# A change to a kernel

A Trainium2 kernel in raw Bass. Each change is traced through the code before it is run; then its result is given, and at the end why.

## The inputs

From the reference program:

~~~python
kernel_name = 'mk_early_fusion_d1_tok_img512_r4_6033d2'
~~~

The reference program's inputs, by name, type and shape:

~~~text
x: float32 [64, 3, 224, 224]
txt: float32 [64, 128, 128]
L0_tok_W: float32 [128, 2352]
L0_tok_b: float32 [128]
L0_tok_class_token: float32 [1, 128]
L0_tok_pos_embed: float32 [65, 128]
L0_attn_W_qkv: float32 [128, 256]
L0_attn_gn_qkv_scale: float32 [256]
L0_attn_gn_qkv_bias: float32 [256]
L0_attn_rel_emb: float32 [32, 511]
L0_attn_gn_out_scale: float32 [128]
L0_attn_gn_out_bias: float32 [128]
L0_ffn_Wg: float32 [128, 8]
L0_ffn_W1: float32 [8, 128, 512]
L0_ffn_b1: float32 [8, 512]
L0_ffn_W2: float32 [8, 512, 128]
L0_ffn_b2: float32 [8, 128]
~~~

## The kernel

This version passes the check below. Parts that the changes do not touch are left out, as marked.

~~~python
from contextlib import ExitStack
import concourse.bass as bass
from concourse import mybir
F32 = mybir.dt.float32
F32R = mybir.dt.float32r
BF16 = mybir.dt.bfloat16
ACT = mybir.ActivationFunctionType
ALU = mybir.AluOpType
AX = mybir.AxisListType.X
P = 128
B, C_IN, IMG = 64, 3, 224
NP_, PATCH = 8, 28
NPATCH = NP_ * NP_
ROWS = C_IN * PATCH
TXT = 128
L = 1 + NPATCH + TXT
PAIRS = B // 2
T2 = 2 * L
H, HD, DK = 8, 16, 8
BH = 2 * H
OCT = 25
LP = 8 * OCT
RW = 2 * L - 1
GRP = 4
NG = (OCT + GRP - 1) // GRP
JC = [(0, 128), (128, L - 128)]
E, FF = 8, 512
NF = E * FF // P
RING = 4
LAG = 3
SUM_LAG = 2
GT = [(0, 97), (97, 97), (194, 96), (290, 96)]
GO = [0, 97, L, L + 96]
GW = 97
LN_EPS, GN_EPS = 1e-5, 1e-4
NB0 = 4
NT0 = B // NB0
PARTS0 = 4
CO = {}
_at = 0
for _n, _w in (("ident", P), ("ones", P), ("g8", P), ("g4", P), ("mask_bh", BH), ("mask_r", 8), ("mask_q", 8), ("place", HD + HD + HD)):
    CO[_n] = (_at, _w)
    _at += _w
NCONST = _at
EARLY = "txt mean1 var1 inv1 bc1 proj gmean gvar gaff qs0 qs1 qs2".split()
OUTPUT = "w2t ot otr ocopy".split()
SCHEDULE = (
    "c qs3 c qs4 c c am0 c am1 c am2 c am3 vt0 vt1 hkeep log0 log1 log2 log3 log4 log5 log6 log7 log8 "
    "log9 log10 log11 log12 c c tr0 tr1 rel0 tr2 rel1 tr3 rel2 tr4 rel3 tr5 rel4 tr6 rel5 rel6 "
    "c pv0 c rec0 pv1 c rec1 place0 txt place1 c c omean mean1 c ovar c var1 oaff c inv1 oh2 c bc1 mean2 c c "
    "var2 proj c inv2 c "
    "gmean bc2 c gvar c gate c gaff c gate2 c top c c bcast w2t xin w2t w2t ot a otr qs0 a ocopy qs1 hres a qs2"
).split()
AHEAD = SCHEDULE.count("a")
assert SCHEDULE.count("c") + AHEAD == NF and SCHEDULE.count("w2t") == LAG and AHEAD <= LAG
FILLS = (OCT + 1) // 2
QS = (0, 5, 10, 15, 20, OCT)
LOGS = 4
def is_first(t):
    return isinstance(t, int) and t == 0
def resident(nc, ctx):
    sb = lambda n, s: ctx.enter_context(nc.sbuf_tensor(n, s, F32))
    return dict(
        con=sb("con", [P, NCONST]),
        wq_z=sb("wq_z", [P, 192]),
        wk_z=sb("wk_z", [P, 192]),
        wv_s=sb("wv_s", [P, P]),
        vec=sb("vec", [P, 16]),
        pos_s=sb("pos_s", [P, 1 + NPATCH]),
        wg_s=sb("wg_s", [P, E]),
        b1_s=sb("b1_s", [P, NF]),
        b2_s=sb("b2_s", [P, E]),
        rv=sb("rv", [P, (LP + P) * HD]),
        w2_s=sb("w2_s", [P, NF, P]),
        rw=sb("rw", [P, RW]),
        const_in=ctx.enter_context(nc.semaphore("const_in")))
N_CONST = 16 * (15 + 8)
def patch_embed(nc, a, tok_scratch, R):
    with ExitStack() as ctx:
        sb = lambda n, s, d=F32: ctx.enter_context(nc.sbuf_tensor(n, s, d))
        sem = lambda n: ctx.enter_context(nc.semaphore(n))
        n = NB0 * NPATCH
        wt_hi, wt_lo = sb("wt_hi", [P, PATCH, P], F32R), sb("wt_lo", [P, PATCH, P], F32R)
        xt = sb("xt", [ROWS, 2, NB0 * NP_ * IMG])
        xh, xl = sb("xh", [P, PATCH, n], F32R), sb("xl", [P, PATCH, n], F32R)
        tok = sb("tok", [P, 2, n])
        wt = xt[:, 1, 0:PATCH * P].rearrange("p (s h) -> p s h", h=P)
        ps = [ctx.enter_context(nc.psum_tensor(f"tok_ps{i}", [P, 512], F32)) for i in range(2)]
        zeroed, w_in, w_hi_ready, w_ready = sem("zeroed"), sem("w_in"), sem("w_hi_ready"), sem("w_ready")
        tok_copied, hi_ready, lo_ready, part_used = (
            sem(n_) for n_ in "tok_copied hi_ready lo_ready part_used".split())
        x_in = [sem(f"x_in{i}") for i in range(2)]
        tok_out = [sem(f"tok_out{i}") for i in range(2)]
        block = ctx.enter_context(nc.Block())
        QS = PATCH // PARTS0
        def load(sp, i, slot):
            for b in range(NB0):
                for c in range(C_IN):
                    src = a["x"][bass.ds(i * NB0 + b, 1), c, :, :].rearrange("b (y r) w -> r (b y) w", r=PATCH)
                    dst = xt[c * PATCH:(c + 1) * PATCH, slot, b * NP_ * IMG:(b + 1) * NP_ * IMG]
                    sp.dma_start(dst.rearrange("r (y w) -> r y w", w=IMG), src).then_inc(x_in[slot], 16)
        def store(sp, i, slot):
            sp.wait_ge(tok_copied, i + 3)
            sp.dma_start(tok_scratch[:, bass.ds(i * NB0, NB0), :],
                         tok[:, slot, :].rearrange("p (b n) -> p b n", b=NB0)).then_inc(tok_out[slot], 16)
        def part_of(slot, k):
            return xt[:, slot, :].rearrange("p (n s) -> p s n", s=PATCH)[:, k * QS:(k + 1) * QS, :]
        @block.sync
        def _(sp):
            sp.dma_start(wt, a["w_tok"]).then_inc(w_in, 16)
            load(sp, 0, 0)
            sp.wait_ge(w_ready, 1)
            load(sp, 1, 1)
            with sp.Fori(0, NT0 // 2 - 1) as k:
                for slot in range(2):
                    sp.wait_ge(lo_ready, k * (2 * PARTS0) + (slot + 1) * PARTS0)
                    load(sp, k * 2 + 2 + slot, slot)
                    store(sp, k * 2 + slot, slot)
            for slot in range(2):
                store(sp, NT0 - 2 + slot, slot)
            for slot in range(2):
                sp.wait_ge(tok_out[slot], NT0 // 2 * 16 + 16)
        @block.gpsimd
        def _(pool):
            for x in (wt_hi, wt_lo):
                nc.gpsimd.memset(x[64:P, :, :].bitcast(F32), 0.0).then_inc(zeroed, 1)
        @block.tensor
        def _(pe):
            mm = nc.tensor.matmul
            pe.wait_ge(w_ready, 1)
            with pe.Fori(0, NT0 // 2) as k:
                for slot in range(2):
                    pe.wait_ge(tok_copied, k * 2 + slot + 1)
                    for q in range(PARTS0):
                        pe.wait_ge(lo_ready, k * (2 * PARTS0) + slot * PARTS0 + q + 1)
                        for s in range(q * QS, (q + 1) * QS):
                            o = ps[slot][:, 0:n]
                            mm(o, wt_hi[:, s, :], xh[:, s, :], start=(s == 0), stop=False)
                            mm(o, wt_hi[:, s, :], xl[:, s, :], start=False, stop=False)
                            m = mm(o, wt_lo[:, s, :], xh[:, s, :], start=False, stop=(s == PATCH - 1))
                        m.then_inc(part_used, 1)
        @block.scalar
        def _(act):
            vec = R["vec"]
            for dst, src in [(R["con"][:, :], a["consts"]), (R["wq_z"][:, 64:128], a["wq"]), (R["wk_z"][:, 64:128], a["wk"]),
                             (R["wv_s"][:, :], a["wv"]), (vec[:, 0:4], a["gn_in"][:, 0:4]), (vec[:, 4:8], a["gn_in"][:, 4:8]),
                             (vec[:, 8:10], a["gn_out"]), (vec[:, 10:11], a["b_tok"]), (vec[:, 11:12], a["cls"]),
                             (R["pos_s"][:, :], a["pos"]), (R["wg_s"][:, :], a["wg"]), (R["b1_s"][:, :], a["b1"]),
                             (R["b2_s"][:, :], a["b2"]), (R["w2_s"][:, :, :], a["w2"]), (R["rv"][:, :], a["rel_v"])]:
                act.dma_start(dst, src).then_inc(R["const_in"], 16)
            for r in range(8):
                c0 = 126 - r
                act.dma_start(R["rw"][r:P - 7 + r:8, :], a["rel_rev"][:, c0:c0 + RW]).then_inc(R["const_in"], 16)
            act.wait_ge(w_in, 16)
            act.wait_ge(zeroed, 4)
            nc.scalar.activation(wt_hi[0:ROWS, :, :], wt, ACT.Copy).then_inc(w_hi_ready, 1)
            def copy_tokens(k, slot):
                act.wait_ge(part_used, k * (2 * PARTS0) + (slot + 2) * PARTS0)
                act.wait_ge(tok_out[slot], k * 16 + 16)
                nc.scalar.activation(tok[:, slot, :], ps[slot][:, 0:n], ACT.Copy).then_inc(tok_copied, 1)
            def split(k, slot, before_last):
                act.wait_ge(x_in[slot], (k + 1) * (16 * C_IN * NB0))
                for q in range(PARTS0):
                    act.wait_ge(part_used, k * (2 * PARTS0) + slot * PARTS0 + q + 1)
                    if q == PARTS0 - 1:
                        before_last()
                    nc.scalar.activation(xh[0:ROWS, q * QS:(q + 1) * QS, :], part_of(slot, q), ACT.Copy).then_inc(hi_ready, 1)
            split(0, 0, lambda: None)
            split(0, 1, lambda: copy_tokens(0, 0))
            with act.Fori(0, NT0 // 2 - 1) as k:
                split(k + 1, 0, lambda: copy_tokens(k, 1))
                split(k + 1, 1, lambda: copy_tokens(k + 1, 0))
            copy_tokens(NT0 // 2 - 1, 1)
        @block.vector
        def _(dve):
            v = nc.vector
            for x in (xh, xl):
                v.memset(x[64:P, :, :].bitcast(F32), 0.0).then_inc(zeroed, 1)
            dve.wait_ge(w_hi_ready, 1)
            v.tensor_tensor(wt_lo[0:ROWS, :, :], wt, wt_hi[0:ROWS, :, :].bitcast(F32), ALU.subtract).then_inc(w_ready, 1)
            dve.sem_inc(tok_copied, 2)
            dve.sem_inc(part_used, PARTS0)
            for slot in range(2):
                dve.sem_inc(tok_out[slot], 16)
            with dve.Fori(0, NT0 // 2) as k:
                for slot in range(2):
                    for q in range(PARTS0):
                        dve.wait_ge(hi_ready, k * (2 * PARTS0) + slot * PARTS0 + q + 1)
                        w = slice(q * QS, (q + 1) * QS)
                        v.tensor_tensor(xl[0:ROWS, w, :], part_of(slot, q), xh[0:ROWS, w, :].bitcast(F32), ALU.subtract).then_inc(lo_ready, 1)
def fused_block(nc, txt, w1, tok_scratch, u_scratch, out, R):
    with ExitStack() as ctx:
        sb = lambda n, s, d=F32: ctx.enter_context(nc.sbuf_tensor(n, s, d))
        sem = lambda n: ctx.enter_context(nc.semaphore(n))
        con, wq_z, wk_z, wv_s, vec, pos_s, wg_s, b1_s, b2_s, rv, w2_s, rw = (
            R[n] for n in "con wq_z wk_z wv_s vec pos_s wg_s b1_s b2_s rv w2_s rw".split())
        K = {n: con[:, a:a + w] for n, (a, w) in CO.items()}
        ident, ones, g8, g4 = K["ident"], K["ones"], K["g8"], K["g4"]
        b2x2 = sb("b2x2", [P, 1])
        half = sb("half", [P, 2])
        w1_hi = sb("w1_hi", [P, NF * P], F32R)
        w1_lo = sb("w1_lo", [P, NF * P], F32R)
        tok = sb("tok2", [P, 2, NPATCH])
        txt_s = sb("txt_s", [P, 2, P])
        h = sb("h", [P, 2, L])
        h2 = sb("h2", [P, T2])
        t1 = sb("t1", [P, 2 * LP])
        t2 = sb("t2", [P, 2 * LP])
        e1 = sb("e1", [P, 2 * LP])
        e2 = sb("e2", [P, 2 * LP])
        q_f, k_f = sb("q_f", [P, LP]), sb("k_f", [P, LP])
        st, st_o = sb("st", [P, 4, 6]), sb("st_o", [P, 2, 6])
        mv, mv_o = sb("mv", [P, 4, 2]), sb("mv_o", [P, 2, 2])
        gst, gst_o = (sb(n, [P, 7, 4]) for n in ("gst", "gst_o"))
        q_bd = sb("q_bd", [P, OCT, BH, 8])
        a_rep = sb("a_rep", [P, BH, LP])
        a_bd = sb("a_bd", [P, OCT, BH, 8])
        mx = sb("mx", [P, 32])
        lp = sb("lp", [P, OCT, L])
        pr = [sb(f"probs{c}", [P, OCT, BH, 8]) for c in range(2)]
        v_pad = [sb(f"v_pad{b}", [P, 2, H, 32]) for b in range(2)]
        one_pad = sb("one_pad", [P, 2, 32])
        top8 = sb("top8", [P, 4, 8])
        dl = sb("dl", [P, 8])
        wait_slot = sb("wait_slot", [P, 4])
        ep = sb("ep", [P, 8])
        rs1, rs2 = sb("rs1", [P, 4]), sb("rs2", [P, 4])
        rs1_t, ep_t = sb("rs1_t", [4, GW]), sb("ep_t", [8, GW])
        rs2_t = ep_t[0:4, :]
        x_hi = sb("x_hi", [P, T2], F32R)
        x_lo = sb("x_lo", [P, T2], F32R)
        ratio = sb("ratio", [P, T2])
        hres = sb("hres", [P, T2])
        gelu1 = sb("gelu1", [P, RING, T2])
        gelu2 = sb("gelu2", [P, RING, T2])
# ... lines 236 to 238 left out
        bank = [ctx.enter_context(nc.psum_tensor(f"bank{i}", [P, 512], F32)) for i in range(8)]
        zb, yb, lg, pv, misc = bank[0:2], bank[2], bank[3:5], bank[5:7], bank[7]
        lt = bank[3:7]
        LN = {"1": (misc, e1, e2, rs1, rs1_t), "2": (pv[0], t1, t2, rs2, rs2_t)}
        names = """w1_in w1_hi_ready w1_split setup_dve setup_pool setup_act tok_in txt_t h_ready qk_ready v_ready
            bn mv_ready gmean gspread gvar gve grstd affine_part affine norm q_spread a_spread a_masked u_out log_ready max_done log_done
            vt v_copied tr_ready tr0_copied tr1_copied wm_done pv_done pv_ready rec_done o_part obn omv omean ospread ovar ove orstd oaff_part oaffine
            onorm h2_ready logits top_done dl_ready e_ready e1_ready p1_ready ep_tr ep_copied bcast_ready
            xp_done ffn_in xh_done gtmp otmp rel_ready z_ready z2_done g_done hres_done h_kept hs_done w2_done ot_ready o_t os_ready out_done""".split()
        S = {n: sem(n) for n in names}
        S["const_in"] = R["const_in"]
        for k in ("1", "2"):
            for n in ("mean", "delta", "square", "var", "vareps", "rstd", "rstd_tr", "rstd_row", "rstd_bc", "x"):
                S[n + k] = sem(n + k)
        GS, GB, OS, OB, BT, CL = vec[:, 0:4], vec[:, 4:8], vec[:, 8:9], vec[:, 9:10], vec[:, 10:11], vec[:, 11:12]
        V2 = lambda t: t[:, 0:T2]
        block = ctx.enter_context(nc.Block())
        def turn(attend, mlp, end, n, late, early):
            f, ahead, w = AHEAD, 0, NF - LAG
            for s in SCHEDULE:
                if s == "c":
                    if n is not None:
                        mlp(f, n)
                    f += 1
                elif s == "a":
                    if late is not None:
                        mlp(ahead, late)
                    ahead += 1
                elif s in OUTPUT:
                    if n is not None:
                        end(s, n, w)
                    w += s == "w2t"
                elif s in EARLY:
                    if early is not None:
                        attend(s, early)
                elif late is not None:
                    attend(s, late)
        def turns(eng, attend, mlp, end, setup=lambda: None):
            for s in EARLY:
                attend(s, 0)
            setup()
            turn(attend, mlp, end, None, 0, 1)
            with eng.Fori(0, PAIRS - 2) as n:
                turn(attend, mlp, end, n, n + 1, n + 2)
            turn(attend, mlp, end, PAIRS - 2, PAIRS - 1, None)
            turn(attend, mlp, end, PAIRS - 1, None, None)
        def ring_wait(eng, sem_, f, n):
            if f >= RING or not is_first(n):
                eng.wait_ge(sem_, n * NF + f - RING + 1)
        @block.sync
        def _(sp):
            def tokens(t, spread_free=lambda: None):
                sp.dma_start(tok[:, :, :], tok_scratch[:, bass.ds(t * 2, 2), :]).then_inc(S["tok_in"], 16)
                spread_free()
                sp.dma_start(txt_s[:, :, :], txt[bass.ds(t * 2, 2), :, :].rearrange("b t c -> t b c")).then_inc(S["tok_in"], 16)
            def spread(t):
                sp.wait_ge(S["norm"], t * 4 + 2)
                for src, x in enumerate((k_f, q_f)):
                    sp.dma_start(u_scratch[src, :, :, :].rearrange("d b i -> b d i"), x[:, :]).then_inc(S["u_out"], 16)
                sp.wait_ge(S["u_out"], t * 32 + 32)
                sp.dma_start(a_rep[:, :, :], u_scratch[:, :, :, :].rearrange("s d b i -> (s d) (b i)").unsqueeze(1)
                             .broadcast_to([2 * DK, 8, BH * LP])).then_inc(S["a_spread"], 16)
            def store(n):
                sp.wait_ge(S["os_ready"], n * 2 + 4)
                for k, (a, w) in enumerate(GT):
                    sp.dma_start(out[bass.ds(n * T2 + a, w), :], o_s[0:w, k, :]).then_inc(S["out_done"], 16)
            tokens(0)
            for piece in range(2):
                sp.dma_start(w1_st[piece].rearrange("d (e f) -> d e f", f=FF),
                             w1[4 * piece:4 * piece + 4, :, :].rearrange("e d f -> d e f")).then_inc(S["w1_in"], 16)
            for t in range(2):
                sp.wait_ge(S["h_ready"], t * 2 + 2)
                tokens(t + 1, lambda: sp.wait_ge(S["log_ready"], t * FILLS) if t else None)
                spread(t)
            with sp.Fori(0, PAIRS - 3) as n:
                sp.wait_ge(S["h_ready"], n * 2 + 6)
                tokens(n + 3, lambda: sp.wait_ge(S["log_ready"], n * FILLS + 2 * FILLS))
                spread(n + 2)
                store(n)
            sp.wait_ge(S["log_ready"], (PAIRS - 1) * FILLS)
            spread(PAIRS - 1)
            store(PAIRS - 3)
            store(PAIRS - 2)
            store(PAIRS - 1)
            sp.wait_ge(S["out_done"], 64 * PAIRS + 64)
        @block.tensor
        def _(pe):
            mm = nc.tensor.matmul
            def w2_step(f, n):
                if f == 0:
                    pe.wait_ge(S["os_ready"], n * 2 + 2)
                pe.wait_ge(S["hs_done"], n * NF + f + 1)
                mm(yb[:, 0:T2], w2_s[:, f, :], gelu1[:, f % RING, :], start=(f == 0), stop=(f == NF - 1)).then_inc(S["w2_done"], 1)
            def mlp(f, n):
                if f == 0:
# ... lines 334 to 336 left out
                z = zb[f % 2][:, 0:T2]
                w = slice(f * P, (f + 1) * P)
                mm(z, w1_hi[:, w], x_hi[:, :], start=True, stop=False)
                mm(z, w1_lo[:, w], x_hi[:, :], start=False, stop=False)
                if f == 0:
                    pe.wait_ge(S["ffn_in"], n * 2 + 2)
                mm(z, w1_hi[:, w], x_lo[:, :], start=False, stop=True).then_inc(S["z_ready"], 1)
                if f >= LAG:
                    w2_step(f - LAG, n)
            def end(s, n, f):
                if s == "w2t":
                    w2_step(f, n)
                elif s == "otr":
                    pe.wait_ge(S["ot_ready"], n + 1)
                    for k, (a, w) in enumerate(GT):
                        i = nc.tensor.transpose(yb[0:w, k * P:(k + 1) * P], hres[:, a:a + w], ident)
                    i.then_inc(S["o_t"], 1)
            def mean_of(k, t):
                pe.wait_ge(S["h_ready" if k == "1" else "h2_ready"], t * 2 + 2)
                src = h[:, :, :].rearrange("p b l -> p (b l)") if k == "1" else h2[:, :]
                mm(LN[k][0][:, 0:T2], ones, src, start=True, stop=True).then_inc(S["mean" + k], 1)
            def var_of(k, t):
                ps, _, sq, _, _ = LN[k]
                pe.wait_ge(S["square" + k], t + 1)
                for i, a in enumerate(GO):
                    m = mm(ps[0:GW, i:i + 1], sq[:, a:a + GW], ones[:, 0:1], start=True, stop=True)
                m.then_inc(S["var" + k], 1)
            def broadcast(ps, rows, first, src):
                for i, a in enumerate(GO):
                    m = mm(ps[:, a:a + GW], ident[0:rows, first + i:first + i + 1].broadcast_to([rows, P]), src,
                           start=True, stop=True)
                return m
            def transpose_v(b, t):
                if b == 0:
                    pe.wait_ge(S["norm"], t * 4 + 4)
                for c, (j0, jn) in enumerate(JC):
                    i = nc.tensor.transpose(misc[0:jn, c * P:(c + 1) * P], e2[:, b * L + j0:b * L + j0 + jn], ident)
                i.then_inc(S["vt"], 1)
            def attend(s, t):
                if s == "txt":
# ... lines 377 to 379 left out
                    for b in range(2):
                        i = nc.tensor.transpose(misc[:, b * P:(b + 1) * P], txt_s[:, b, :], ident)
                    i.then_inc(S["txt_t"], 1)
                elif s in ("mean1", "mean2"):
# ... lines 384 to 386 left out
                elif s in ("inv1", "inv2"):
                    pe.wait_ge(S["rstd" + s[3]], t + 1)
                    ps, _, _, rs, _ = LN[s[3]]
                    nc.tensor.transpose(ps[0:4, 0:GW], rs[0:GW, 0:4], ident[0:GW, 0:GW]).then_inc(S["rstd_tr" + s[3]], 1)
                elif s in ("bc1", "bc2"):
                    pe.wait_ge(S["rstd_row" + s[2]], t + 1)
                    ps, _, _, _, rs_t = LN[s[2]]
                    broadcast(ps, 4, 0, rs_t[:, :]).then_inc(S["rstd_bc" + s[2]], 1)
                elif s == "proj":
                    pe.wait_ge(S["x1"], t + 1)
                    for wz, c0 in ((wq_z, 0), (wk_z, 256)):
                        for b in range(2):
                            i = mm(misc[:, c0:c0 + L], wz[:, 64 - 64 * b:192 - 64 * b], e2[:, b * L:(b + 1) * L],
                                   start=(b == 0), stop=(b == 1))
                    i.then_inc(S["qk_ready"], 1)
                    mm(lg[0][:, 0:T2], wv_s[:, :], V2(e2), start=True, stop=True).then_inc(S["v_ready"], 1)
                elif s == "gmean":
                    pe.wait_ge(S["mv_ready"], t * 4 + 4)
                    mm(lg[1][:, 0:4], g8, mv[:, :, 0], start=True, stop=True).then_inc(S["gmean"], 1)
                elif s == "gvar":
                    pe.wait_ge(S["gspread"], t + 1)
                    mm(lg[1][:, 0:4], g8, gst[:, 3, :], start=True, stop=True).then_inc(S["gvar"], 1)
                elif s == "vt0":
                    transpose_v(0, t)
                elif s[:3] == "log":
                    i = int(s[3:])
                    if i == 0:
                        pe.wait_ge(S["q_spread"], t * (len(QS) - 1) + len(QS) - 1)
                        pe.wait_ge(S["a_masked"], t * 4 + 4)
                    elif i >= LOGS:
                        pe.wait_ge(S["log_done"], t * FILLS + i - LOGS + 1)
                    for k in range(2 if 2 * i + 1 < OCT else 1):
                        o = 2 * i + k
                        dst = lt[i % LOGS][:, k * 256:k * 256 + L]
                        mm(dst, q_bd[:, o, :, :], k_f[:, 0:L], start=True, stop=False)
                        m = mm(dst, a_bd[:, o, :, :], rw[:, 192 - 8 * o:192 - 8 * o + L], start=False, stop=True)
                    m.then_inc(S["log_ready"], 1)
                elif s[:2] == "tr":
# ... lines 425 to 428 left out
                    for c, (j0, jn) in enumerate(JC):
                        if g > 0:
                            pe.wait_ge(S[f"tr{c}_copied"], t * NG + g)
                        for o in octs:
                            m = nc.tensor.transpose(lg[c][0:jn, (o - octs[0]) * P:(o - octs[0] + 1) * P],
                                                    lp[:, o, j0:j0 + jn], ident)
                        m.then_inc(S["tr_ready"], 1)
# ... lines 436 to 438 left out
                elif s in ("pv0", "pv1"):
# ... lines 440 to 442 left out
                    for e in range(2):
                        for c, (j0, jn) in enumerate(JC):
                            for z in range(2):
                                for j in range(H // 2):
                                    hh = 2 * j + e
                                    w = v_pad[b][0:jn, c, hh, :] if z == 0 else one_pad[0:jn, e, :]
                                    m = mm(pv[b][32 * j:32 * j + 32, 256 * z:256 * z + LP], w,
                                           pr[c][0:jn, :, H * b + hh, :], start=(e == 0 and c == 0 and z == 0),
                                           stop=False, skip_group_check=True, tile_position=(0, 32 * j))
                    m.then_inc(S["pv_done"], 1)
                elif s[:3] == "rel":
# ... lines 454 to 459 left out
                    for o in octs:
                        part = pv[g % 2][:, (o - octs[0]) * P:(o - octs[0] + 1) * P]
                        mm(part, rv[:, (8 * o + P) * HD:(8 * o + P) * HD + P], pr[0][:, o, :, :], start=True, stop=False)
                        m = mm(part, rv[0:JC[1][1], 8 * o * HD:8 * o * HD + P], pr[1][0:JC[1][1], o, :, :],
                               start=False, stop=True)
                    m.then_inc(S["rel_ready"], 1)
# ... lines 466 to 475 left out
                elif s == "omean":
                    pe.wait_ge(S["omv"], t * 2 + 2)
                    mm(pv[0][:, 0:2], g4, mv_o[:, :, 0], start=True, stop=True).then_inc(S["omean"], 1)
                elif s == "ovar":
                    pe.wait_ge(S["ospread"], t + 1)
                    mm(pv[0][:, 0:2], g4, gst_o[:, 3, 0:2], start=True, stop=True).then_inc(S["ovar"], 1)
                elif s == "gate":
                    pe.wait_ge(S["x2"], t + 1)
# ... lines 484 to 486 left out
                elif s == "top":
                    pe.wait_ge(S["p1_ready"], t + 1)
                    nc.tensor.transpose(pv[0][0:8, 0:GW], ep[0:GW, :], ident[0:GW, 0:GW]).then_inc(S["ep_tr"], 1)
                elif s == "bcast":
                    pe.wait_ge(S["ep_copied"], t + 1)
# ... lines 492 to 494 left out
            pe.wait_ge(S["setup_dve"], 9)
            turns(pe, attend, mlp, end, lambda: pe.wait_ge(S["w1_split"], 2))
        @block.vector
        def _(dve):
            v = nc.vector
            def carry_wait(k):
                v.memset(wait_slot[:, k:k + 1], 0.0)
            def mlp(f, n):
                dve.wait_ge(S["z_ready"], n * NF + f + 1)
                ring_wait(dve, S["hs_done"], f, n)
                v.tensor_tensor(gelu2[:, f % RING, :], zb[f % 2][:, 0:T2], ratio[:, :], ALU.mult).then_inc(S["z2_done"], 1)
            def end(s, n, _f):
                if s == "ot":
                    dve.wait_ge(S["w2_done"], n * NF + NF)
                    dve.wait_ge(S["hres_done"], n + 1)
                    v.tensor_tensor(hres[:, :], yb[:, 0:T2], hres[:, :], ALU.add).then_inc(S["ot_ready"], 1)
                elif s == "ocopy":
                    dve.wait_ge(S["o_t"], n + 1)
                    dve.wait_ge(S["out_done"], n * 64 + 64)
                    v.tensor_copy(o_s[0:GW, 0:2, :], yb[0:GW, 0:2 * P].rearrange("p (k c) -> p k c", k=2)).then_inc(S["os_ready"], 1)
                    v.tensor_copy(o_s[0:96, 2:4, :], yb[0:96, 2 * P:4 * P].rearrange("p (k c) -> p k c", k=2)).then_inc(S["os_ready"], 1)
            def layernorm(s, k, t):
                src = h[:, :, :].rearrange("p b l -> p (b l)") if k == "1" else h2[:, :]
                ps, delta, sq, rs, rs_t = LN[k]
                if s == "mean":
                    dve.wait_ge(S["mean" + k], t + 1)
                    v.tensor_tensor(V2(delta), src, ps[:, 0:T2], ALU.subtract).then_inc(S["delta" + k], 1)
                    dve.wait_ge(S["delta" + k], t + 1)
                    v.tensor_tensor(V2(sq), V2(delta), V2(delta), ALU.mult).then_inc(S["square" + k], 1)
                elif s == "var":
                    dve.wait_ge(S["var" + k], t + 1)
                    v.tensor_scalar(rs[0:GW, 0:4], ps[0:GW, 0:4], LN_EPS, None, ALU.add).then_inc(S["vareps" + k], 1)
                elif s == "inv":
                    dve.wait_ge(S["rstd_tr" + k], t + 1)
                    v.tensor_copy(rs_t[:, :], ps[0:4, 0:GW]).then_inc(S["rstd_row" + k], 1)
                else:
                    dve.wait_ge(S["rstd_bc" + k], t + 1)
                    v.tensor_tensor(V2(sq), V2(delta), ps[:, 0:T2], ALU.mult).then_inc(S["x" + k], 1)
            def group_spread(m, stats, gs, psum, ready, tmp, done, t):
                gm, dm, d2, spread = (gs[:, i, 0:m] for i in range(4))
                dve.wait_ge(ready, t + 1)
                v.tensor_copy(gm, psum)
                v.tensor_tensor(dm, stats[:, 0:m, 0], psum, ALU.subtract).then_inc(tmp, 1)
                dve.wait_ge(tmp, t * 2 + 1)
                v.tensor_tensor(d2, dm, dm, ALU.mult).then_inc(tmp, 1)
                dve.wait_ge(tmp, t * 2 + 2)
                v.tensor_tensor(spread, d2, stats[:, 0:m, 1], ALU.add).then_inc(done, 1)
            def group_affine(m, gs, rstd, part, done, scale, bias, t):
                gm, _, d2, _, rs, sc, bi = (gs[:, i, 0:m] for i in range(7))
                dve.wait_ge(rstd, t + 1)
                v.tensor_tensor(sc, scale, rs, ALU.mult).then_inc(part, 1)
                dve.wait_ge(part, t * 2 + 1)
                v.tensor_tensor(d2, gm, sc, ALU.mult).then_inc(part, 1)
                dve.wait_ge(part, t * 2 + 2)
                v.tensor_tensor(bi, bias, d2, ALU.subtract).then_inc(done, 1)
            def reciprocal(b, t):
                dve.wait_ge(S["pv_done"], t * 2 + b + 1)
                v.reciprocal(t2[:, b * LP:b * LP + L], pv[b][:, 256:256 + L]).then_inc(S["rec_done"], 1)
            def attend(s, t):
# ... lines 554 to 583 left out
                elif s == "gvar":
                    dve.wait_ge(S["gvar"], t + 1)
                    v.tensor_scalar(gst[:, 4, :], lg[1][:, 0:4], GN_EPS, None, ALU.add).then_inc(S["gve"], 1)
                elif s == "gaff":
                    group_affine(4, gst, S["grstd"], S["affine_part"], S["affine"], GS, GB, t)
# ... lines 589 to 631 left out
                elif s == "ovar":
                    dve.wait_ge(S["ovar"], t + 1)
                    v.tensor_scalar(gst_o[:, 4, 0:2], pv[0][:, 0:2], GN_EPS, None, ALU.add).then_inc(S["ove"], 1)
                elif s == "oaff":
                    group_affine(2, gst_o, S["orstd"], S["oaff_part"], S["oaffine"],
# ... lines 637 to 642 left out
                elif s == "gate":
# ... lines 644 to 647 left out
                    dve.wait_ge(S["top_done"], t * 4 + 4)
                    v.tensor_tensor(dl[0:GW, 0:4], top8[0:GW, :, 1], top8[0:GW, :, 0], ALU.subtract).then_inc(S["dl_ready"], 1)
                elif s == "gate2":
                    dve.wait_ge(S["e_ready"], t + 1)
                    v.tensor_scalar(dl[0:GW, 4:8], ep[0:GW, 0:4], 1.0, None, ALU.add).then_inc(S["e1_ready"], 1)
                    dve.wait_ge(S["e1_ready"], t + 1)
                    v.reciprocal(ep[0:GW, 4:8], dl[0:GW, 4:8]).then_inc(S["p1_ready"], 1)
# ... lines 655 to 660 left out
                elif s == "xin":
# ... lines 662 to 664 left out
                    dve.wait_ge(S["xh_done"], t + 1)
                    v.tensor_tensor(x_lo[:, :], V2(t1), x_hi[:, :].bitcast(F32), ALU.subtract).then_inc(S["ffn_in"], 1)
                elif s == "hres":
                    if not is_first(t):
                        dve.wait_ge(S["o_t"], t)
                    v.tensor_scalar(hres[:, :], h2[:, :], b2x2[:, :], None, ALU.add).then_inc(S["hres_done"], 1)
            z = S["setup_dve"]
            v.memset(wq_z[:, 0:64], 0.0); v.memset(wq_z[:, 128:192], 0.0)
            v.memset(wk_z[:, 0:64], 0.0); v.memset(wk_z[:, 128:192], 0.0)
            v.memset(q_f[:, :], 0.0); v.memset(k_f[:, :], 0.0).then_inc(z, 2)
            v.memset(half[:, 0:1], -0.5).then_inc(z, 1)
            v.memset(half[:, 1:2], 2.718281828459045).then_inc(z, 1)
            v.memset(v_pad[0][:, :, :, :], 0.0); v.memset(v_pad[1][:, :, :, :], 0.0).then_inc(z, 1)
            dve.wait_ge(z, 5)
# ... lines 679 to 687 left out
            dve.wait_ge(z, 8)
            v.tensor_scalar(b2x2[:, :], b2x2[:, :], 2.0, None, ALU.mult).then_inc(z, 1)
            dve.sem_inc(S["out_done"], 64)
            dve.sem_inc(S["os_ready"], 2)
            def split_w1():
                for piece in range(2):
                    dve.wait_ge(S["w1_hi_ready"], piece + 1)
                    a = slice(2048 * piece, 2048 * piece + 2048)
                    v.tensor_tensor(w1_lo[:, a], w1_st[piece], w1_hi[:, a].bitcast(F32), ALU.subtract).then_inc(S["w1_split"], 1)
            turns(dve, attend, mlp, end, split_w1)
        @block.scalar
        def _(act):
            a = nc.scalar.activation
            def mlp(f, n):
                act.wait_ge(S["z2_done"], n * NF + f + 1)
                ring_wait(act, S["w2_done"], f, n)
                a(gelu1[:, f % RING, :], zb[f % 2][:, 0:T2], ACT.Gelu, bias=b1_s[:, f:f + 1]).then_inc(S["g_done"], 1)
                a(gelu2[:, f % RING, :], gelu2[:, f % RING, :], ACT.Gelu, bias=b1_s[:, f:f + 1]).then_inc(S["g_done"], 1)
            def copy_v(b, t):
                act.wait_ge(S["vt"], t * 2 + b + 1)
                if not is_first(t):
                    act.wait_ge(S["pv_done"], t * 2 - 1 + b)
                for c, (j0, jn) in enumerate(JC):
                    blk = v_pad[b][0:jn, c, :, :].rearrange("p h n -> p (h n)")
                    dst = bass.AP(tensor=blk.tensor, offset=blk.offset, ap=[list(blk.ap[0]), [64, H // 2], [32 + HD, 2], [1, HD]])
                    a(dst, misc[0:jn, c * P:(c + 1) * P].rearrange("p (j e d) -> p j e d", j=H // 2, e=2),
                      ACT.Copy).then_inc(S["v_copied"], 1)
            def attend(s, t):
                if s == "gaff":
                    act.wait_ge(S["affine"], t + 1)
                    sc, bi = gst[:, 5, :], gst[:, 6, :]
                    for k, dst in enumerate((q_f, k_f)):
# ... lines 720 to 726 left out
                elif s == "hkeep":
                    if not is_first(t):
                        act.wait_ge(S["hres_done"], t)
                    a(h2[:, :], h[:, :, :].rearrange("p b l -> p (b l)"), ACT.Copy).then_inc(S["h_kept"], 1)
                elif s[:3] == "log":
                    i = int(s[3:])
                    w = 2 if 2 * i + 1 < OCT else 1
                    if i == 0 and not is_first(t):
                        act.wait_ge(S["pv_ready"], t * 2)
                    act.wait_ge(S["max_done"], t * FILLS + i + 1)
                    for k in range(w):
                        o = 2 * i + k
                        m = a(lp[:, o, 0:L], lt[i % LOGS][:, k * 256:k * 256 + L], ACT.Exp, bias=mx[:, o:o + 1])
                    m.then_inc(S["log_done"], 1)
                elif s[:2] == "tr":
                    g, jn = int(s[2]), JC[1][1]
                    w = min(OCT, (g + 1) * GRP) - g * GRP
                    act.wait_ge(S["tr_ready"], t * 2 * NG + 2 * g + 2)
                    a(pr[1][0:jn, g * GRP:g * GRP + w, :, :].rearrange("p o b r -> p (o b r)"),
                      lg[1][0:jn, 0:w * P], ACT.Copy).then_inc(S["tr1_copied"], 1)
                elif s == "vt1":
                    copy_v(1, t)
                elif s == "oaff":
                    act.wait_ge(S["oaffine"], t + 1)
                    for b in range(2):
                        bs = slice(b * LP, b * LP + L)
                        a(t2[:, bs], t1[:, bs], ACT.Identity, bias=gst_o[:, 6, b:b + 1], scale=gst_o[:, 5, b:b + 1]).then_inc(S["onorm"], 1)
                elif s == "xin":
                    act.wait_ge(S["xp_done"], t + 1)
                    a(x_hi[:, :], V2(t1), ACT.Copy).then_inc(S["xh_done"], 1)
            act.wait_ge(S["setup_dve"], 7)
            act.wait_ge(S["const_in"], N_CONST)
            act.wait_ge(S["w1_in"], 32)
            for piece in range(2):
                a(w1_hi[:, 2048 * piece:2048 * piece + 2048], w1_st[piece], ACT.Copy).then_inc(S["w1_hi_ready"], 1)
            turns(act, attend, mlp, lambda s, n, f: None)
        @block.gpsimd
        def _(pool):
            g = nc.gpsimd
            def gelu_sum(f, n):
                pool.wait_ge(S["g_done"], n * (2 * NF) + 2 * f + 2)
                g.tensor_tensor(gelu1[:, f % RING, :], gelu1[:, f % RING, :], gelu2[:, f % RING, :], ALU.add).then_inc(S["hs_done"], 1)
            def mlp(f, n):
                if f >= SUM_LAG:
                    gelu_sum(f - SUM_LAG, n)
            def end(s, n, f):
                if s == "w2t" and f >= NF - SUM_LAG:
                    gelu_sum(f, n)
            def rsqrt(x, ready, done, t):
                pool.wait_ge(ready, t + 1)
                g.tensor_tensor(x, x, half[0:x.shape[0], 0:1].broadcast_to(list(x.shape)), ALU.pow).then_inc(done, 1)
            def attend(s, t):
                if s in ("var1", "var2"):
                    rsqrt(LN[s[3]][3][0:GW, 0:4], S["vareps" + s[3]], S["rstd" + s[3]], t)
                elif s == "gvar":
                    rsqrt(gst[:, 4, :], S["gve"], S["grstd"], t)
                elif s == "ovar":
                    rsqrt(gst_o[:, 4, 0:2], S["ove"], S["orstd"], t)
                elif s[:2] == "qs":
                    o0, o1 = QS[int(s[2]):int(s[2]) + 2]
                    if s == "qs0":
                        pool.wait_ge(S["norm"], t * 4 + 2)
                        if not is_first(t):
                            pool.wait_ge(S["log_ready"], t * FILLS)
                    g.tensor_tensor(q_bd[:, o0:o1, :, :],
                                    q_f[:, 8 * o0:8 * o1].rearrange("p (o r) -> p o r", r=8).unsqueeze(2).broadcast_to([P, o1 - o0, BH, 8]),
                                    K["mask_bh"].unsqueeze(1).unsqueeze(3).broadcast_to([P, o1 - o0, BH, 8]), ALU.mult).then_inc(S["q_spread"], 1)
                elif s == "gate":
                    pool.wait_ge(S["dl_ready"], t + 1)
                    g.tensor_tensor(ep[0:GW, 0:4], half[0:GW, 1:2].broadcast_to([GW, 4]), dl[0:GW, 0:4], ALU.pow).then_inc(S["e_ready"], 1)
            pool.wait_ge(S["setup_dve"], 7)
            pool.wait_ge(S["const_in"], N_CONST)
            turns(pool, attend, mlp, end)
def build(nc, a, out):
    tok_scratch = nc.dram_tensor("tok_scratch", (P, B, NPATCH), F32, kind="Internal").ap()
    u_scratch = nc.dram_tensor("u_scratch", (2, DK, BH, LP), F32, kind="Internal").ap()
    with ExitStack() as ctx:
        R = resident(nc, ctx)
        patch_embed(nc, a, tok_scratch, R)
        fused_block(nc, a["txt"], a["w1"], tok_scratch, u_scratch, out.rearrange("b l c -> (b l) c"), R)
# ... lines 807 to 809 left out
    def put(name, value):
        a, w = CO[name]
        c[:, a:a + w] = value
# ... lines 813 to 823 left out
def kernel(**inputs):
# ... lines 825 to 830 left out
    def gn_columns(v):
        q, k, val = (v.reshape(H, 2 * HD)[:, s].reshape(-1) for s in parts)
        return [np.concatenate([q, q]), np.concatenate([k, k]), val, val]
# ... lines 834 to 849 left out
    aps = {k[3:]: nc.dram_tensor(k, v.shape, mybir.dt.from_np(v.dtype), kind="ExternalInput").ap() for k, v in arrays.items()}
    out = nc.dram_tensor("out", (B, L, P), F32, kind="ExternalOutput").ap()
# ... lines 852 to 854 left out
~~~

## The check

Each version is built for the chip and then run in the instruction-level simulator with its race detector on. The run must end, and the outputs must be finite and agree with the reference within bounds. A version can fail by a data race, a semaphore race, a deadlock, NaN or inf, wrong values, a read of memory that it has not written, or a refusal by the build. The simulator fills memory that was never written with NaN and refuses most reads of bytes that still belong to an earlier tile.

## Change 1, to the kernel above

~~~diff
--- before.py
+++ after.py
@@ -35,7 +35,7 @@
 LN_EPS, GN_EPS = 1e-5, 1e-4
 NB0 = 4
 NT0 = B // NB0
-PARTS0 = 4
+QS0 = PATCH // 4
 CO = {}
 _at = 0
 for _n, _w in (("ident", P), ("ones", P), ("g8", P), ("g4", P), ("mask_bh", BH), ("mask_r", 8), ("mask_q", 8), ("place", HD + HD + HD)):
@@ -80,65 +80,53 @@
         sb = lambda n, s, d=F32: ctx.enter_context(nc.sbuf_tensor(n, s, d))
         sem = lambda n: ctx.enter_context(nc.semaphore(n))
         n = NB0 * NPATCH
-        wt_hi, wt_lo = sb("wt_hi", [P, PATCH, P], F32R), sb("wt_lo", [P, PATCH, P], F32R)
-        xt = sb("xt", [ROWS, 2, NB0 * NP_ * IMG])
-        xh, xl = sb("xh", [P, PATCH, n], F32R), sb("xl", [P, PATCH, n], F32R)
+        wt = sb("wt", [P, PATCH, P])
+        xt = sb("xt", [ROWS, 2, n * PATCH])
+        xs = sb("xs", [P, 2, PATCH, n])
         tok = sb("tok", [P, 2, n])
-        wt = xt[:, 1, 0:PATCH * P].rearrange("p (s h) -> p s h", h=P)
         ps = [ctx.enter_context(nc.psum_tensor(f"tok_ps{i}", [P, 512], F32)) for i in range(2)]
-        zeroed, w_in, w_hi_ready, w_ready = sem("zeroed"), sem("w_in"), sem("w_hi_ready"), sem("w_ready")
-        tok_copied, hi_ready, lo_ready, part_used = (
-            sem(n_) for n_ in "tok_copied hi_ready lo_ready part_used".split())
+        zeroed, w_in, x_used, tok_copied, act_packed, dve_packed = (
+            sem(n_) for n_ in "zeroed w_in x_used tok_copied act_packed dve_packed".split())
         x_in = [sem(f"x_in{i}") for i in range(2)]
         tok_out = [sem(f"tok_out{i}") for i in range(2)]
         block = ctx.enter_context(nc.Block())
-        QS = PATCH // PARTS0
+        HALF = PATCH // 2
+        X_ALL = 16 * C_IN * NB0
         def load(sp, i, slot):
             for b in range(NB0):
                 for c in range(C_IN):
                     src = a["x"][bass.ds(i * NB0 + b, 1), c, :, :].rearrange("b (y r) w -> r (b y) w", r=PATCH)
                     dst = xt[c * PATCH:(c + 1) * PATCH, slot, b * NP_ * IMG:(b + 1) * NP_ * IMG]
                     sp.dma_start(dst.rearrange("r (y w) -> r y w", w=IMG), src).then_inc(x_in[slot], 16)
-        def store(sp, i, slot):
-            sp.wait_ge(tok_copied, i + 3)
-            sp.dma_start(tok_scratch[:, bass.ds(i * NB0, NB0), :],
-                         tok[:, slot, :].rearrange("p (b n) -> p b n", b=NB0)).then_inc(tok_out[slot], 16)
-        def part_of(slot, k):
-            return xt[:, slot, :].rearrange("p (n s) -> p s n", s=PATCH)[:, k * QS:(k + 1) * QS, :]
+        def steps(slot, s0, s1):
+            return xt[:, slot, :].rearrange("p (n s) -> p s n", s=PATCH)[:, s0:s1, :]
         @block.sync
         def _(sp):
-            sp.dma_start(wt, a["w_tok"]).then_inc(w_in, 16)
             load(sp, 0, 0)
-            sp.wait_ge(w_ready, 1)
+            sp.wait_ge(zeroed, 1)
+            sp.dma_start(wt[0:ROWS, :, :], a["w_tok"]).then_inc(w_in, 16)
             load(sp, 1, 1)
             with sp.Fori(0, NT0 // 2 - 1) as k:
                 for slot in range(2):
-                    sp.wait_ge(lo_ready, k * (2 * PARTS0) + (slot + 1) * PARTS0)
+                    sp.wait_ge(act_packed, k * 4 + 2 * slot + 2)
+                    sp.wait_ge(dve_packed, k * 4 + 2 * slot + 2)
                     load(sp, k * 2 + 2 + slot, slot)
-                    store(sp, k * 2 + slot, slot)
-            for slot in range(2):
-                store(sp, NT0 - 2 + slot, slot)
-            for slot in range(2):
-                sp.wait_ge(tok_out[slot], NT0 // 2 * 16 + 16)
         @block.gpsimd
         def _(pool):
-            for x in (wt_hi, wt_lo):
-                nc.gpsimd.memset(x[64:P, :, :].bitcast(F32), 0.0).then_inc(zeroed, 1)
+            nc.gpsimd.memset(wt[64:P, :, :], 0.0).then_inc(zeroed, 1)
+            nc.gpsimd.memset(xs[64:P, 1, :, :], 0.0).then_inc(zeroed, 1)
         @block.tensor
         def _(pe):
-            mm = nc.tensor.matmul
-            pe.wait_ge(w_ready, 1)
+            pe.wait_ge(w_in, 16)
             with pe.Fori(0, NT0 // 2) as k:
                 for slot in range(2):
                     pe.wait_ge(tok_copied, k * 2 + slot + 1)
-                    for q in range(PARTS0):
-                        pe.wait_ge(lo_ready, k * (2 * PARTS0) + slot * PARTS0 + q + 1)
-                        for s in range(q * QS, (q + 1) * QS):
-                            o = ps[slot][:, 0:n]
-                            mm(o, wt_hi[:, s, :], xh[:, s, :], start=(s == 0), stop=False)
-                            mm(o, wt_hi[:, s, :], xl[:, s, :], start=False, stop=False)
-                            m = mm(o, wt_lo[:, s, :], xh[:, s, :], start=False, stop=(s == PATCH - 1))
-                        m.then_inc(part_used, 1)
+                    for s in range(PATCH):
+                        if s % QS0 == 0:
+                            half, part = divmod(s // QS0, 2)
+                            pe.wait_ge((act_packed, dve_packed)[half], k * 4 + 2 * slot + part + 1)
+                        m = nc.tensor.matmul(ps[slot][:, 0:n], wt[:, s, :], xs[:, slot, s, :], start=(s == 0), stop=(s == PATCH - 1))
+                    m.then_inc(x_used, 1)
         @block.scalar
         def _(act):
             vec = R["vec"]
@@ -151,43 +139,44 @@
             for r in range(8):
                 c0 = 126 - r
                 act.dma_start(R["rw"][r:P - 7 + r:8, :], a["rel_rev"][:, c0:c0 + RW]).then_inc(R["const_in"], 16)
-            act.wait_ge(w_in, 16)
-            act.wait_ge(zeroed, 4)
-            nc.scalar.activation(wt_hi[0:ROWS, :, :], wt, ACT.Copy).then_inc(w_hi_ready, 1)
+            def pack(k, slot):
+                act.wait_ge(x_used, k * 2 + slot + 1)
+                act.wait_ge(x_in[slot], k * X_ALL + X_ALL)
+                for s in (0, QS0):
+                    nc.scalar.activation(xs[0:ROWS, slot, s:s + QS0, :], steps(slot, s, s + QS0), ACT.Copy).then_inc(act_packed, 1)
             def copy_tokens(k, slot):
-                act.wait_ge(part_used, k * (2 * PARTS0) + (slot + 2) * PARTS0)
+                act.wait_ge(x_used, k * 2 + slot + 3)
                 act.wait_ge(tok_out[slot], k * 16 + 16)
                 nc.scalar.activation(tok[:, slot, :], ps[slot][:, 0:n], ACT.Copy).then_inc(tok_copied, 1)
-            def split(k, slot, before_last):
-                act.wait_ge(x_in[slot], (k + 1) * (16 * C_IN * NB0))
-                for q in range(PARTS0):
-                    act.wait_ge(part_used, k * (2 * PARTS0) + slot * PARTS0 + q + 1)
-                    if q == PARTS0 - 1:
-                        before_last()
-                    nc.scalar.activation(xh[0:ROWS, q * QS:(q + 1) * QS, :], part_of(slot, q), ACT.Copy).then_inc(hi_ready, 1)
-            split(0, 0, lambda: None)
-            split(0, 1, lambda: copy_tokens(0, 0))
+                act.wait_ge(tok_copied, k * 2 + slot + 3)
+                act.dma_start(tok_scratch[:, bass.ds(k * (2 * NB0) + slot * NB0, NB0), :],
+                              tok[:, slot, :].rearrange("p (b n) -> p b n", b=NB0)).then_inc(tok_out[slot], 16)
+            act.wait_ge(zeroed, 3)
+            pack(0, 0)
             with act.Fori(0, NT0 // 2 - 1) as k:
-                split(k + 1, 0, lambda: copy_tokens(k, 1))
-                split(k + 1, 1, lambda: copy_tokens(k + 1, 0))
+                pack(k, 1)
+                copy_tokens(k, 0)
+                pack(k + 1, 0)
+                copy_tokens(k, 1)
+            pack(NT0 // 2 - 1, 1)
+            copy_tokens(NT0 // 2 - 1, 0)
             copy_tokens(NT0 // 2 - 1, 1)
+            for slot in range(2):
+                act.wait_ge(tok_out[slot], NT0 // 2 * 16 + 16)
         @block.vector
         def _(dve):
-            v = nc.vector
-            for x in (xh, xl):
-                v.memset(x[64:P, :, :].bitcast(F32), 0.0).then_inc(zeroed, 1)
-            dve.wait_ge(w_hi_ready, 1)
-            v.tensor_tensor(wt_lo[0:ROWS, :, :], wt, wt_hi[0:ROWS, :, :].bitcast(F32), ALU.subtract).then_inc(w_ready, 1)
+            nc.vector.memset(xs[64:P, 0, :, :], 0.0).then_inc(zeroed, 1)
             dve.sem_inc(tok_copied, 2)
-            dve.sem_inc(part_used, PARTS0)
+            dve.sem_inc(x_used, 2)
+            dve.wait_ge(zeroed, 3)
             for slot in range(2):
                 dve.sem_inc(tok_out[slot], 16)
             with dve.Fori(0, NT0 // 2) as k:
                 for slot in range(2):
-                    for q in range(PARTS0):
-                        dve.wait_ge(hi_ready, k * (2 * PARTS0) + slot * PARTS0 + q + 1)
-                        w = slice(q * QS, (q + 1) * QS)
-                        v.tensor_tensor(xl[0:ROWS, w, :], part_of(slot, q), xh[0:ROWS, w, :].bitcast(F32), ALU.subtract).then_inc(lo_ready, 1)
+                    dve.wait_ge(x_used, k * 2 + slot + 1)
+                    dve.wait_ge(x_in[slot], k * X_ALL + X_ALL)
+                    for s in (HALF, HALF + QS0):
+                        nc.vector.tensor_copy(xs[0:ROWS, slot, s:s + QS0, :], steps(slot, s, s + QS0)).then_inc(dve_packed, 1)
 def fused_block(nc, txt, w1, tok_scratch, u_scratch, out, R):
     with ExitStack() as ctx:
         sb = lambda n, s, d=F32: ctx.enter_context(nc.sbuf_tensor(n, s, d))
~~~

### Trace

1. The hunks in diff order.
   - Constants: `PARTS0` goes and `QS0 = PATCH // 4` = 7 comes in.
   - Buffers: the split pairs `wt_hi/wt_lo` and `xh/xl` are replaced by one `wt`, and by `xs` with two slots. `xt` keeps its size, and `wt` no longer lives inside `xt`.
   - Semaphores: now `zeroed, w_in, x_used, tok_copied, act_packed, dve_packed`, plus `x_in` and `tok_out`.
   - Sync: loads x chunk 0, waits `zeroed`, loads the weights into `wt[0:ROWS]`, then loads the later chunks. `store` is gone.
   - GpSimd: zeroes `wt[64:P]` and `xs[64:P, 1]`.
   - TensorE: one fp32 matmul per step into `ps[slot]`.
   - ScalarE: packs steps 0..13, copies tokens and issues the token stores.
   - VectorE: zeroes `xs[64:P, 0]`, gives the starting credits and packs steps 14..27.

2. Space and shapes. Old bytes per partition: 2·14336 + 57344 + 2·28672 + 2048. New: 14336 + 57344 + 57344 + 2048, which is smaller. `n * PATCH` = 256·28 = 7168 equals `NB0 * NP_ * IMG` = 4·8·224. The PSUM output is 256 fp32, 1 KiB, inside one bank. Operands are `wt[:, s, :]` [128,128] and `xs[:, slot, s, :]` [128,256], both fp32, as in the later projections. This place closes.

3. PE handshake. `dve.sem_inc(tok_copied, 2)` and `dve.sem_inc(x_used, 2)` are the starting credits.
   - Chunk 0 (k=0, slot 0): PE waits `tok_copied` ≥ 1, then `act_packed` ≥ 1 at s=0, ≥ 2 at s=7, and `dve_packed` ≥ 1 at s=14, ≥ 2 at s=21. Its last matmul raises `x_used` to 3.
   - Chunk 2 (k=1, slot 0): PE waits `tok_copied` ≥ 3, which is the copy of chunk 0 out of `ps[0]`, and `act_packed` ≥ 5, which is the first piece of that chunk.
   - Chunk 15 (k=7, slot 1): `tok_copied` ≥ 16 means chunk 13 was copied out of `ps[1]`.
   
   Bank reuse is ordered.

4. Reuse of `xs`. Does packing overwrite a slot still being read? `pack(1, 0)` waits `x_used` ≥ 3, which is chunk 0's final matmul. VectorE waits the same `k * 2 + slot + 1`. TensorE matmuls complete in program order, as the Trainium skill's TensorE page states, so the last increment covers the earlier reads. For chunk 15 the wait is 16, that is, chunk 13 used. It holds.

5. Reuse of `xt`. The load of chunk 2 into slot 0 follows `act_packed` ≥ 2 and `dve_packed` ≥ 2, so both readers are finished with chunk 0. The last trip, k=6 slot 1, waits for 28 on each and loads chunk 15. Each load gives `x_in[slot]` 12·16 = 192 = `X_ALL`, waited for as the full multiple. The next load into the slot cannot start until both packers passed that wait, so the counts do not mix.

6. Token stores. `copy_tokens(0, 0)` waits `x_used` ≥ 3 and `tok_out[0]` ≥ 16 (the credit), writes `tok[:, 0]`, then waits `tok_copied` ≥ 3 before its DMA. The second use of slot 0 waits `tok_out[0]` ≥ 32, the full first store. The end waits 8·16 + 16 = 144 = `NT0 // 2 * 16 + 16`, so `tok_scratch` has landed before the block ends.

7. Progress. ScalarE order is pack 0, pack 1, copy 0, pack 2, copy 1, and so on. Pack 2 needs the load of chunk 2, which needs only the packs of chunk 0, and `x_used` 3, which needs only PE on chunk 0. VectorE packs chunk 1 under the credit and chunk 2 after the same `x_used` 3. No cycle shows. The credits also come from VectorE before any PE increment is possible, because PE needs `dve_packed`, which follows the credits in that queue.

8. The zero fill, with `ROWS` = 84. The memset of `wt[64:P]` and the weight DMA into `wt[0:ROWS]` both write partitions 64..83. The DMA has to come second, or zeros replace real weights. What orders them? Sync has `sp.wait_ge(zeroed, 1)`. The increments of `zeroed` are:
   - GpSimd, memset of `wt[64:P]`, +1;
   - GpSimd, memset of `xs[64:P, 1]`, +1;
   - VectorE, `nc.vector.memset(xs[64:P, 0, :, :], 0.0).then_inc(zeroed, 1)`, +1.

9. Can the VectorE increment meet the value 1? Nothing precedes that memset on its queue inside this block, and it waits for nothing; the same holds for the GpSimd memset of `wt`. The Trainium skill's architecture page says the engines run in parallel and synchronize only through semaphores, so the two increments have no order. With VectorE first, `zeroed` is 1 while the `wt` fill may still be running. Sync passes and starts the DMA on the same bytes in partitions 64..83. A value of 1 does not identify its producer.

10. Could another line close this? `load(sp, 0, 0)` comes before the wait, but issuing DMAs waits for neither memset. Sync waits on nothing else before the weight DMA. The full counts, `act.wait_ge(zeroed, 3)` and `dve.wait_ge(zeroed, 3)`, protect the writes to `xs[0:ROWS]` but hold back neither Sync nor `w_in`. Likely durations favour the GpSimd fill of 3584 elements over the VectorE fill of 7168, so values may well come out right on a given run. That is timing, not an order. The ambiguity stays open.

11. The other new waits, tested alike. `tok_copied`, `x_used` and `tok_out` each have a VectorE credit and one later producer, and that producer is causally behind the credit (step 7 for the first two; for `tok_out`, ScalarE waits 16 on that slot before its DMA). `act_packed` and `dve_packed` each have one producer engine. `w_in` has one DMA. PE's reads of the zero rows are covered, since ScalarE waited for all three fills before its first pack. Only `zeroed` at 1 is mixed.

12. Weighing. Handshakes, space and stores close. The wait for 1 on `zeroed` can be met by either of two unordered engines' increments on every schedule, while the overlapping write of `wt[64:84]` is the consequence on some of them. The forecast is that the race check reports the semaphore race; a data race on `wt` is the alternative name for the same fault.

Verdict before the run: it fails with a semaphore race (chance of passing: 5 in 100).

### Result

The version failed with a semaphore race.

~~~text
SemaphoreRace: SP (I-65) waits for semaphore $101 zeroed >= 1, which can be met by Pool (I-239) (incremented it to 1) and also by DVE (I-444) (incremented it to 3): on hardware the wait may pass after either.
~~~

## Trying a fix

Steps 8 and 9 found this fault: Sync (SP) waits for `zeroed` >= 1, met by Pool's increment to 1 or DVE's, which this run placed at 3. The repair must make the wait count the `wt` fill; all three fills together leave no choice of producer.

~~~diff
--- before.py
+++ after.py
@@ -104,5 +104,5 @@
         def _(sp):
             load(sp, 0, 0)
-            sp.wait_ge(zeroed, 1)
+            sp.wait_ge(zeroed, 3)
             sp.dma_start(wt[0:ROWS, :, :], a["w_tok"]).then_inc(w_in, 16)
             load(sp, 1, 1)
~~~

The block makes exactly three increments of `zeroed`, so 3 requires every fill, including the one of `wt`, before the weight DMA. None of the three memsets waits for Sync, so no cycle arises, and chunk 0's load is already issued. The other counts and the space are unchanged. The remaining risk is a second fault hidden by this early stop, in the credits, the packing or the token stores; steps 3 to 7 hold on recounting, so that risk looks small. Chance of passing: 93 in 100.

The patched version passed the check.

The run confirms that the patched version passes, race detector included; it was not run on a chip. The patch cures the fault and adds more order than needed: the weight DMA, and `load(sp, 1, 1)` behind it, now also wait for both `xs` fills, which touch neither `wt` nor `xt`. What it gives up is that possible overlap. No part of the change is taken back, and the printed code shows no other place to mend.

## Why change 1 failed

The rule comes from the message: a wait must not be one that an increment it was not meant to count can meet. Such an increment is safe when it is ordered after the wait or after the increments that the wait counts. VectorE's increment was ordered after neither. A wait for 3 counts all three fills, so it may pass after any of them came last.

Before the change the weights landed in `xt`, which no memset touched. The copy into the zero-filled `wt_hi` came behind `act.wait_ge(zeroed, 4)`, the total of the four fills.

A chip could be harmed. `ROWS` is 84, so the fill and the DMA both write partitions 64..83 of `wt`. The architecture page has engines running in parallel, ordered only by semaphores, so if VectorE increments first, the fill may still be writing while weights arrive, and zeros may replace some of them. That order was not run.

The trace in hindsight. The forecast before the first run was right, and by the real cause. Step 9 decided it, and step 10 showed that the full-count waits on ScalarE and VectorE do not hold back Sync's weight DMA; both hold.

The byte sums, the waits of 16, 28 and 144 and the credits agree with the code on recount.

Step 10's remark that the shorter GpSimd fill probably finishes first fits the order in the message. The run of the patched version showed no second fault, and the handshakes closed in steps 3 to 7 are unchanged in it.

To carry over. When a change makes an engine wait for less than the full count of a semaphore that several engines increment, check which increment can arrive first; if another engine's unordered increment can stand in for one that the wait was meant to count, the wait does not show that the intended work is done.
